# A change to a kernel

A Trainium2 kernel in raw Bass for eight cores. Each change is traced through the code before it is run; then its result is given, and at the end why.

## The inputs

From the reference program:

~~~python
kernel_name = 'mk_flamingo_gated_d2_seqx_r8_7586e9'
~~~

The reference program's inputs, by name, type and shape, before any split over the cores:

~~~text
x: float32 [64, 64, 256]
ctx_512: float32 [64, 64, 64]
g_xattn: float32 [2]
g_ffn: float32 [2]
L0_ffn_gate_w: float32 [1024, 256]
L0_ffn_gate_b: float32 [1024]
L0_ffn_val_w: float32 [1024, 256]
L0_ffn_val_b: float32 [1024]
L0_ffn_out_w: float32 [256, 1024]
L0_ffn_out_b: float32 [256]
L1_xattn_Wq: float32 [2048, 256]
L1_xattn_w_kc_q: float32 [16, 128, 192]
L1_xattn_w_kc_kv: float32 [16, 128, 64]
L1_xattn_W_qr: float32 [16, 192, 64]
L1_xattn_W_kr: float32 [16, 64, 64]
L1_xattn_Wo: float32 [256, 2048]
L1_ffn_gate_w: float32 [8, 256]
L1_ffn_gate_b: float32 [8]
L1_ffn_bias: float32 [8]
L1_ffn_w1: float32 [8, 176, 256]
L1_ffn_b1: float32 [8, 176]
L1_ffn_w2: float32 [8, 256, 176]
L1_ffn_b2: float32 [8, 256]
~~~

## The kernel

This version passes the check below. Parts that the changes do not touch are left out, as marked.

~~~python
from contextlib import ExitStack
import numpy as np
import concourse.bass as bass
from concourse import mybir
ALU = mybir.AluOpType
ACT = mybir.ActivationFunctionType
AX = mybir.AxisListType
F32 = mybir.dt.float32
F16 = mybir.dt.float16
BF16 = mybir.dt.bfloat16
U16 = mybir.dt.uint16
CORES = 8
P = 128
ALL_BATCH, SEQ, D = 64, 64, 256
BATCH = ALL_BATCH // CORES
TILES = BATCH * SEQ // P
CD = 64
EPS = 1e-5
HID = 1024
# ... lines 20 to 22 left out
PAIRS1 = HEADS1 // 2
GROUP = 4
GROUPS = HEADS1 // GROUP
EXPERTS, EH = 8, 176
EB = EXPERTS * EH // P
ROUND0 = 1536.0
MAGIC = float(2 ** 23 + 0x6600)
BIG = float(1.5 * 2 ** 23)
S_Q = 2.0 ** 6
S_K = 2.0 ** 4
S_L = 2.0 ** 6
S_P = 8.0
S_R = 2.0 ** 20
GATES = 32
WARM = 12
# ... lines 38 to 44 stand in the diff
    return {name: slice(int(a), int(b)) for name, a, b in zip(sizes, at[:-1], at[1:])}, int(at[-1])
def in_order(*stages):
    items = [(number, n, i, len(numbers)) for n, (work, numbers) in enumerate(stages) for i, number in enumerate(numbers)]
    for number, n, i, count in sorted(items):
        if count == 1:
            stages[n][0]()
        else:
            stages[n][0](i, i % 2)
def build(nc, d, out):
    with ExitStack() as ctx:
        def sb(name, shape, dt=F32):
            return ctx.enter_context(nc.sbuf_tensor(name, shape, dt))
        def sem(name):
            return ctx.enter_context(nc.semaphore(name))
        xs = sb("xs", [P, TILES, D])
# ... lines 60 to 62 left out
        khT = sb("khT", [P, BATCH, SEQ], F16)
        klT = sb("klT", [P, BATCH, SEQ], F16)
        early_at, n_early = offsets(EARLY)
        tables_at, n_tables = offsets(TABLES)
        late_at, n_late = offsets(LATE)
        halves_at, n_halves = offsets(HALVES)
        early = sb("early", [P, n_early])
        tables = sb("tables", [P, n_tables])
        late = sb("late", [P, n_late])
        halves = sb("halves", [P, n_halves], U16)
        graw, idf, rowhalf = (early[:, early_at[n]] for n in ("g", "ident", "rowhalf"))
        kvmask = early[:, early_at["kvmask"]].bitcast(F16)
        lomask = early[:, early_at["lomask"]].rearrange("p (b k) -> p b k", b=2)
        cosT, sinT, cosN, sinN = (tables[:, tables_at[n]] for n in ("cosT", "sinT", "cosN", "sinN"))
        before = late[:, late_at["before"]].rearrange("p (a b) -> p a b", a=8)
        rowsel, gb, gbias, b1c, bo = (late[:, late_at[n]] for n in ("rowsel", "gb", "gbias", "b1", "bo"))
        gwT = late[:, late_at["gwT"]].rearrange("p (c e) -> p c e", c=2)
        b2f = late[0:3 * GATES, late_at["b2"]]
        bgvf = late[0:16, late_at["bgv"]]
# ... lines 82 to 89 stand in the diff
        half = sb("half", [P, 1])
        ones_sum = sb("ones_sum", [P, P])
        gam = sb("gam", [P, 4])
        rgam = sb("rgam", [P, 4])
        wabs = sb("wabs", [P, 3])
        wgv = sb("wgv", [P, 2, 2 * HID], BF16)
        wow = sb("wow", [P, 8, D], BF16)
        bgv = sb("bgv", [6, 2 * HID], BF16)
        rcol = sb("rcol", [16, 2])
        bpart = sb("bpart", [16, 3, P], BF16)
        wA = sb("wA", [P, 2, HEADS1 * CD])
        wB = sb("wB", [P, PAIRS1, D])
        warm = wA[:, 0, 0:256].bitcast(F16)
        w1T = sb("w1T", [P, 2, EXPERTS * EH])
        w2T = sb("w2T", [P, EB, D])
        gb8 = sb("gb8", [P, EXPERTS])
        b2s = sb("b2s", [3 * GATES, 3, D], BF16)
# ... lines 107 to 113 stand in the diff
            def __init__(self, at):
                self.at = at
            def take(self, shape, dt=F32, rows=P):
                n = int(np.prod(shape))
                words = n if dt == F32 else (n + 1) // 2
                a = arena[0:rows, self.at:self.at + words]
                self.at += words + words % 2
                assert self.at <= ARENA
                if dt != F32:
                    a = a.bitcast(dt)
                names = "abcdef"[:len(shape)]
                if len(shape) > 1:
                    a = a.rearrange(f"p ({' '.join(names)}) -> p {' '.join(names)}", **dict(zip(names, shape)))
                return a
        class Norm:
            bn, agg, var, rstd, shift, xn = (sem(f"ln_{n}") for n in ("bn", "agg", "var", "rstd", "shift", "xn"))
            def __init__(self, layer, mem, scale):
                self.base = layer * TILES
# ... lines 132 to 134 left out
                self.out = mem.take([2, D])
        def stats(v, ln, x_ready, left=()):
# ... lines 137 to 152 left out
            def variance(t, p):
                v.wait_ge(ln.agg, ln.base + t + 1)
                v.tensor_scalar(ln.ve[:, p, :], ln.mv[:, p, 1:2], EPS, ln.scale ** -2, ALU.add, ALU.mult).then_inc(ln.var, 1)
            return sums, moments, variance
        def rstd(g, ln):
            def f(t, p):
# ... lines 159 to 163 left out
                g.tensor_scalar(ln.sh[:, p, :], ln.mv[:, p, 0:1], ln.rs[:, p, :], -1.0, ALU.mult, ALU.mult).then_inc(ln.shift, 1)
# ... lines 165 to 176 left out
        ld_early, ld_tables, ld_late, ld_halves, ld_x0, ld_x, ld_ctx, ld_kT, ld_kTs, ld_w0, ld_w1, ld_w2, ld_bias = (sem(f"ld_{n}") for n in (
            "early", "tables", "late", "halves", "x0", "x", "ctx", "kT", "kTs", "w0", "w1", "w2", "bias"))
        warm_done, init_done, tanh_done, gate_done, g_done = sem("warm_done"), sem("init_done"), sem("tanh_done"), sem("gate_done"), sem("g_done")
        k_hi, k_lo, b2_done, b2_joined = (sem(n) for n in ("k_hi", "k_lo", "b2_done", "b2_joined"))
        q_abs, q_sum, q_gam, q_rg, q_r1, q_r2, q_bf, q_bias = (
            sem(f"q_{n}") for n in ("abs", "sum", "gam", "rg", "r1", "r2", "bf", "bias"))
        m_ld = [sem("m_ld0"), sem("m_ld1")]
        m_ez = sem("m_ez")
        m_u, m_ue, m_v, m_ve, m_a, m_ah, m_b, m_bh = (
            sem(f"m_{n}") for n in ("u", "ue", "v", "ve", "a", "ah", "b", "bh"))
        m1 = Arena(0)
        ln1 = Norm(0, m1, S_Q)
        qA = m1.take([2, 2, 4, SEQ], F16)
        qB = m1.take([2, 2, 4, SEQ], F16)
        kA = m1.take([2, 2, 8, SEQ], F16)
        kB = m1.take([2, 2, 8, SEQ], F16)
# ... lines 193 to 198 left out
        (a_qt, a_qe, a_qb, a_ql, a_kx, a_ky, a_kb, a_p1, a_mx, a_mt, a_nm, a_s, a_exp, a_vx, a_pv, a_oe, a_o, a_rec, a_att,
         a_x, a_vz) = (sem(f"a_{n}") for n in (
             "qt", "qe", "qb", "ql", "kx", "ky", "kb", "p1", "mx", "mt", "nm", "s", "exp", "vx", "pv", "oe", "o", "rec", "att",
             "x", "vz"))
        m0 = Arena(m1.at)
        dq_in = m0.take([2, GROUP, 2, RR], rows=QC)
        et_in = m0.take([2, GROUP // 2, 2, CD])
        cq_in = m0.take([2, GROUP, 2, KD], rows=QC)
        wq_in = m0.take([2, GROUP, D])
        ckv_in = m0.take([2, GROUP, CD])
        wo_in = m0.take([2, GROUP, D])
        usb = m0.take([GROUP // 2, KD])
        vsb = m0.take([GROUP, CD])
        m3 = Arena(0)
        ln3 = Norm(2, m3, 1.0)
        xT3 = m3.take([2, 2, P])
        qa = m3.take([2, 2, PAIRS1, P], F16)
# ... lines 216 to 233 stand in the diff
        m2.at = ffn_at
        sil = m2.take([2, HID])
        val = m2.take([2, HID])
        hm = m2.take([2, HID])
        ln2 = Norm(1, m2, 1.0)
        gx = m2.take([2, 4])
        sg = m2.take([2, 2])
        xm = m2.take([2, D])
# ... lines 242 to 244 left out
        rqT = m2.take([2, P], BF16, rows=6)
        gh = m2.take([2, 4])
        hqT = m2.take([2, 8, P], BF16)
        xb = m2.take([2, D])
        (f_ab, f_c1, f_c2, f_c3, f_sc, f_xm, f_rq, f_tr, f_xe, f_gp, f_vp, f_sil, f_h, f_ha, f_h1, f_h2,
         f_hm, f_ht, f_he, f_o, f_xb, f_x) = (sem(f"f_{n}") for n in (
             "ab", "c1", "c2", "c3", "sc", "xm", "rq", "tr", "xe", "gp", "vp", "sil", "h", "ha", "h1",
             "h2", "hm", "ht", "he", "o", "xb", "x"))
        m5 = Arena(m2.at)
# ... lines 254 to 269 left out
        cT16 = m4.take([2, P], BF16, rows=3 * GATES)
        hf = m4.take([2, EB * P])
        sh4 = m4.take([2, EB * P])
        (e_tr, e_te, e_hf, e_sc, e_s1, e_rt, e_md, e_th, e_rk, e_cc, e_ct, e_cte, e_h, e_sl, e_cb2, e_y, e_x,
         e_out) = (sem(f"e_{n}") for n in (
# ... lines 275 to 277 left out
        CHUNKS4 = [(0, 4), (4, 8), (8, EB)]
# ... lines 279 to 286 left out
        def keys_high(engine, t):
            return engine.tensor_tensor(kA[:, t % 2], khT[:, bass.ts(t, 2), :].unsqueeze(2).broadcast_to([P, 2, 8, SEQ]),
                                        kvmask.unsqueeze(1).unsqueeze(3).broadcast_to([P, 2, 8, SEQ]), ALU.mult)
        block = ctx.enter_context(nc.Block())
        @block.sync
        def _(sp):
# ... lines 293 to 312 left out
            sp.dma_start(late[:, :], d["late"]).then_inc(ld_late, 16)
            sp.dma_start(halves[:, :], d["halves"]).then_inc(ld_halves, 16)
# ... lines 315 to 317 left out
            for row, part in enumerate((0, 1, 2, 0, 1, 0)):
                sp.dma_start(bgv[row:row + 1, :].rearrange("o (r n) -> o r n", r=16), bpart[:, part, :]).then_inc(ld_bias, 16)
# ... lines 320 to 322 left out
            for t in range(TILES):
                sp.wait_ge(e_x, t + 1)
                sp.dma_start(out[bass.ts(t, P), :], xs[:, t, :]).then_inc(e_out, 16)
            sp.wait_ge(e_out, 16 * TILES)
        @block.gpsimd
        def _(g):
# ... lines 329 to 339 left out
            def bias_scale():
                g.wait_ge(ld_late, 16)
                g.wait_ge(q_rg, 1)
                for k in range(2):
                    g.tensor_scalar(rcol[:, k:k + 1], rowsel[0:16, k:k + 1], rgam[0:16, k:k + 1], None, ALU.mult).then_inc(q_bias, 1)
                g.wait_ge(q_bias, 2)
                g.tensor_tensor(rcol[:, 0:1], rcol[:, 0:1], rcol[:, 1:2], ALU.add).then_inc(q_bias, 1)
                g.wait_ge(q_bias, 3)
                g.tensor_scalar(bgvf, bgvf, rcol[:, 0:1], None, ALU.mult).then_inc(q_bias, 1)
            def bias_parts(n, p):
                g.wait_ge(q_bias, 4 + 2 * n)
                g.tensor_copy(bpart[:, n, :], bgvf).then_inc(q_bias, 1)
                if n < 2:
                    g.wait_ge(q_bias, 5 + 2 * n)
                    g.tensor_tensor(bgvf, bgvf, bpart[:, n, :], ALU.subtract).then_inc(q_bias, 1)
# ... lines 355 to 360 left out
            def a_keys(t, p):
# ... lines 362 to 367 left out
                g.tensor_tensor(kB[:, p], src.unsqueeze(2).broadcast_to([P, 2, 8, SEQ]),
                                lomask.unsqueeze(3).broadcast_to([P, 2, 8, SEQ]), ALU.mult).then_inc(a_kb, 1)
            def a_values(t, p):
# ... lines 371 to 375 left out
                g.tensor_tensor(vx[:, p].rearrange("t n (k i) -> t n k i", k=2)[:, :, :, 0:8],
                                ctx2[:, bass.ts(t, 2), :].rearrange("t b (n k i) -> t (b n) k i", n=4, k=2),
                                rowhalf.unsqueeze(1).unsqueeze(3).broadcast_to([P, 8, 2, 8]),
                                ALU.mult).then_inc(a_vx, 1)
            def f_rparts(t, p):
# ... lines 381 to 386 left out
                g.tensor_tensor(rres[:, p, 0:1], r, rpart[:, p, 0:1], ALU.subtract).then_inc(f_rq, 1)
# ... lines 388 to 390 left out
                g.tensor_tensor(rres[:, p, 1:2], rres[:, p, 0:1], rpart[:, p, 3:4], ALU.subtract).then_inc(f_rq, 1)
                g.wait_ge(f_rq, 5 * t + 4)
                g.tensor_copy(rpart[:, p, 5:6], rres[:, p, 1:2]).then_inc(f_rq, 1)
            def f_round(t, p):
# ... lines 395 to 399 left out
                g.tensor_scalar(hm[:, p], val[:, p], gh[:, p, 2:3], MAGIC, ALU.mult, ALU.add).then_inc(f_hm, 1)
            def f_xbias(t, p):
                if t == 0:
                    g.wait_ge(gate_done, 2)
                g.wait_ge(a_x, t + 1)
                if t >= 2:
                    g.wait_ge(f_x, t - 1)
                g.tensor_tensor(xb[:, p], xs[:, t, :], bo, ALU.add).then_inc(f_xb, 1)
            def zero_blocks(n, p):
                tiles = bass.ts(n % 2, TILES // 2)
# ... lines 410 to 413 left out
            def router_bias():
                g.wait_ge(ld_late, 16)
                g.tensor_tensor(gb8[:, :], gb, gbias, ALU.add).then_inc(g_done, 1)
            def b2_parts(n, p):
                if n == 0:
                    g.wait_ge(ld_late, 16)
# ... lines 420 to 422 left out
                if n < 2:
                    g.wait_ge(b2_done, 2 * n + 1)
                    g.tensor_tensor(b2f, b2f, b2s[:, n, :], ALU.subtract).then_inc(b2_done, 1)
            def table(x):
                return x.unsqueeze(1).broadcast_to([P, BATCH, x.shape[1]])
            def l_keys(step, p):
                if step == 0:
                    g.wait_ge(ld_kT, 16)
                    g.wait_ge(ld_tables, 16)
                    g.tensor_tensor(kt1, kT[:, :, :], table(cosT), ALU.mult).then_inc(l_k1, 1)
                elif step == 1:
                    g.wait_ge(ld_kTs, 16)
                    g.wait_ge(ld_tables, 16)
                    g.tensor_tensor(kt2, kTs[:, :, :], table(sinT), ALU.mult).then_inc(l_k2, 1)
                else:
                    g.wait_ge(l_k1, 1)
                    g.wait_ge(l_k2, 1)
                    g.tensor_tensor(kt1, kt1, kt2, ALU.add).then_inc(l_k3, 1)
            def l_values(step, p):
                if step == 0:
# ... lines 443 to 445 left out
                    g.tensor_tensor(kt1, ctx2[:, :, :], table(cosN), ALU.mult).then_inc(l_v1, 1)
                elif step == 1:
# ... lines 448 to 450 left out
                    for h in range(2):
                        lo = slice(32 * h, 32 * h + 32)
                        hi = slice(32 - 32 * h, 64 - 32 * h)
                        last = g.tensor_tensor(kt2[:, :, lo], ctx2[:, :, hi], table(sinN[:, lo]), ALU.mult)
                    last.then_inc(l_v2, 1)
                else:
                    g.wait_ge(l_v1, 1)
                    g.wait_ge(l_v2, 1)
                    g.tensor_tensor(kt1, kt1, kt2, ALU.add).then_inc(l_v3, 1)
            def e_comb(t, p):
# ... lines 461 to 465 left out
                g.tensor_scalar(comb[:, p], th4[:, p], 1.0, None, ALU.add).then_inc(e_cc, 1)
                g.wait_ge(e_cc, 7 * t + 1)
                g.tensor_tensor(comb[:, p], comb[:, p], half4[:, p], ALU.mult).then_inc(e_cc, 1)
                g.wait_ge(e_cc, 7 * t + 2)
                g.tensor_copy(cpart[:, p, :, 0:8], comb[:, p].unsqueeze(1).broadcast_to([P, 3, EXPERTS])).then_inc(e_cc, 1)
                g.wait_ge(e_cc, 7 * t + 3)
                g.tensor_tensor(cres[:, p, 0], comb[:, p], cpart[:, p, 0, 0:8], ALU.subtract).then_inc(e_cc, 1)
                g.wait_ge(e_cc, 7 * t + 4)
                g.tensor_copy(cpart[:, p, :, 8:16], cres[:, p, 0].unsqueeze(1).broadcast_to([P, 3, EXPERTS])).then_inc(e_cc, 1)
                g.wait_ge(e_cc, 7 * t + 5)
                g.tensor_tensor(cres[:, p, 1], cres[:, p, 0], cpart[:, p, 0, 8:16], ALU.subtract).then_inc(e_cc, 1)
                g.wait_ge(e_cc, 7 * t + 6)
                g.tensor_copy(cpart[:, p, :, 16:24], cres[:, p, 1].unsqueeze(1).broadcast_to([P, 3, EXPERTS])).then_inc(e_cc, 1)
# ... lines 479 to 500 left out
        def _(a):
# ... lines 502 to 553 left out
            def f_xevac(t, p):
# ... lines 555 to 558 left out
                a.activation(xqT[:, p], bank[0][:, 0:P].bitcast(F16).rearrange("p (c n) -> p c n", c=2),
                             ACT.Copy, bias=-ROUND0)
                a.activation(rqT[:, p], bank[0][0:6, 2 * P:2 * P + P // 2].bitcast(BF16), ACT.Copy).then_inc(f_xe, 1)
            def f_silu(j):
                def f(t, p):
# ... lines 564 to 569 left out
                    a.activation(sil[:, p, j * 512:(j + 1) * 512], bank[GATE2[j]][:, :], ACT.Silu, scale=sg[:, p, 0:1]).then_inc(f_sil, 1)
                return f
            def f_hevac(t, p):
# ... lines 573 to 575 left out
                a.activation(hqT[:, p], bank[6][:, :].bitcast(F16).rearrange("p (c n) -> p c n", c=8),
# ... lines 577 to 590 left out
            def l_qevac(j):
                def f(t, p):
                    if t >= 2 and j == 0:
                        a.wait_ge(l_s, 2 * t - 2)
# ... lines 595 to 598 left out
            def l_nmax(t, p):
                a.wait_ge(l_mt, t + 1)
                if t >= 2:
                    a.wait_ge(l_s, 2 * t - 2)
                a.activation(nm3[:, p], bank[3][0:16, 0:P], ACT.Copy, scale=-1.0, bias=S_P * S_L * S_K).then_inc(l_nm, 1)
            def l_exps(b):
                def f(t, p):
                    a.wait_ge(l_s, 2 * t + b + 1)
                    if t >= 2:
                        a.wait_ge(l_pv, 2 * t + b - 3)
                    if t >= 2 and b == 0:
                        a.wait_ge(l_sum, t - 1)
                    a.activation(PT3[:, p, b], bank[4][:, :], ACT.Exp, scale=1.0 / (S_L * S_K)).then_inc(l_exp, 1)
                return f
            def l_revac(b):
                def f(t, p):
                    a.wait_ge(l_rb, 2 * t + b + 1)
                    if t:
                        a.wait_ge(l_c, 2 * t + b - 1)
                    a.activation(rb3[:, b], bank[6][:, :], ACT.Copy).then_inc(l_re, 1)
# ... lines 619 to 635 left out
            def e_silu(c):
                def f(t, p):
                    j0, j1 = CHUNKS4[c]
                    if t == 0 and c == 0:
                        a.wait_ge(ld_late, 16)
# ... lines 641 to 689 left out
        def _(pe):
# ... lines 691 to 701 left out
            def u_product(g, p):
# ... lines 703 to 707 left out
                for pair in range(GROUP // 2):
                    for c in range(2):
                        for r in range(2):
                            h = 2 * pair + r
                            last = pe.matmul(bank[2][RR * r:RR * r + RR, pair * KD:(pair + 1) * KD], dq_in[:, p, h, c, :], cq_in[:, p, h, c, :],
                                             start=(c == 0), stop=(c == 1))
                last.then_inc(m_u, 1)
            def v_product(g, p):
                pe.wait_ge(m_ue, g + 1)
                for pair in range(GROUP // 2):
                    last = pe.matmul(bank[2][:, pair * 2 * CD:(pair + 1) * 2 * CD], usb[:, pair, :],
                                     et_in[:, p, pair].rearrange("p r i -> p (r i)"), start=True, stop=True)
# ... lines 720 to 727 left out
            def b_product(g, p):
                pe.wait_ge(m_ah, g + 1)
                for h in range(GROUP):
                    r = h % 2
                    last = pe.matmul(bank[2][CD * r:CD * r + CD, (h // 2) * D:(h // 2 + 1) * D], ckv_in[:, p, h, :], wo_in[:, p, h, :],
# ... lines 733 to 763 left out
            def a_scores(j):
                def f(t, p):
# ... lines 766 to 773 left out
                    for c in range(2):
                        pair = 2 * (j % 2) + c
                        dst = bank[4 + j % 2][:, c * D:(c + 1) * D]
                        pe.matmul(dst, kA[:, p, b, 2 * pair:2 * pair + 2, :].rearrange("p k n -> p (k n)"),
                                  qA[:, p, b].rearrange("p g n -> p (g n)"), start=True, stop=False)
                        last = pe.matmul(dst, kB[0:80, p, b, 2 * pair:2 * pair + 2, :].rearrange("p k n -> p (k n)"),
# ... lines 780 to 782 left out
            def a_weighted(j):
                def f(t, p):
# ... lines 785 to 790 left out
                    for c in range(2):
                        pair = 2 * (j % 2) + c
                        dst = bank[6][32 * pair:32 * pair + 32, :].rearrange("p (g b n) -> p g b n", g=4, b=2)
                        last = pe.matmul(dst[:, :, b], vx[:, p, 4 * b + pair, :],
                                         PT1[:, p, j, c * D:(c + 1) * D].rearrange("p (g n) -> p g n", g=4), start=True, stop=True)
# ... lines 796 to 806 left out
            def f_trans(t, p):
# ... lines 808 to 811 left out
                else:
                    pe.wait_ge(ld_halves, 16)
                    pe.wait_ge(a_qe, TILES)
                    pe.wait_ge(a_ql, TILES)
                q = xm[:, p, :].bitcast(F16).rearrange("p (n two) -> p n two", two=2)[:, :, 0]
                dst = bank[0][:, 0:P].bitcast(F16)
                for c in range(2):
                    pe.transpose(dst[:, c * P:(c + 1) * P], q[:, c * P:(c + 1) * P], id16)
                pe.transpose(bank[0][0:6, 2 * P:2 * P + P // 2].bitcast(BF16), rpart[:, p, :], idb).then_inc(f_tr, 1)
            def f_prod(k, j):
                made, done, into = ((f_gp, f_sil, GATE2), (f_vp, f_h, VAL2))[k]
                def f(t, p):
# ... lines 824 to 826 left out
                    else:
                        pe.wait_ge(q_bf, k + 1)
                        pe.wait_ge(ld_bias, 96)
                        if k == 0 and j == 0:
                            pe.wait_ge(a_mx, 4 * TILES)
                        elif k == 0:
                            pe.wait_ge(a_nm, TILES)
                        else:
                            pe.wait_ge(a_exp, 4 * TILES)
                    dst = bank[into[j]][:, :]
                    cols = slice(k * HID + j * 512, k * HID + (j + 1) * 512)
                    for c in range(2):
                        pe.matmul(dst, xqT[:, p, c, :], wgv[:, c, cols], start=(c == 0), stop=False)
                    pe.matmul(dst, rqT[:, p], bgv[:, cols], start=False, stop=True).then_inc(made, 1)
                return f
            def f_htrans(t, p):
# ... lines 843 to 845 left out
                else:
                    pe.wait_ge(ld_halves, 16)
                    pe.wait_ge(a_oe, TILES)
                q = hm[:, p, :].bitcast(F16).rearrange("p (n two) -> p n two", two=2)[:, :, 0]
                dst = bank[6][:, :].bitcast(F16)
                for c in range(8):
                    last = pe.transpose(dst[:, c * P:(c + 1) * P], q[:, c * P:(c + 1) * P], id16)
                last.then_inc(f_ht, 1)
            def f_outp(t, p):
# ... lines 855 to 857 left out
                else:
                    pe.wait_ge(q_bf, 3)
                    pe.wait_ge(a_att, TILES)
                for c in range(8):
                    last = pe.matmul(bank[7][:, 0:D], hqT[:, p, c, :], wow[:, c, :], start=(c == 0), stop=(c == 7))
                last.then_inc(f_o, 1)
            def l_trans(t, p):
# ... lines 865 to 867 left out
                else:
                    pe.wait_ge(f_xe, TILES)
# ... lines 870 to 872 left out
            def l_query(j):
                def f(t, p):
# ... lines 875 to 879 left out
                    else:
                        pe.wait_ge(m_ah, GROUPS)
                        pe.wait_ge(f_sil, 2 * TILES)
                    for k in range(4):
                        pair = 4 * j + k
                        for c in range(2):
                            last = pe.matmul(bank[1][:, k * P:(k + 1) * P], wA[:, c, pair * P:(pair + 1) * P], xT3[:, p, c, :],
# ... lines 887 to 899 left out
                        for k in range(4):
                            last = pe.matmul(bank[2][64 * b:64 * b + 64, k * P:(k + 1) * P],
                                             qa[:, p, 0, 4 * j + k, 64 * b:64 * b + 64], kbd[:, t, 0, b], start=True, stop=True)
                    last.then_inc(l_p1, 1)
                return f
            def l_maxT(t, p):
                pe.wait_ge(l_mx, 2 * t + 2)
                if t:
# ... lines 908 to 913 stand in the diff
                    if b == 0:
                        pe.wait_ge(l_nm, t + 1)
                        pe.wait_ge(l_kl, 2)
                        pe.wait_ge(l_ql, 2 * t + 2)
                    if 2 * t + b:
                        pe.wait_ge(l_exp, 2 * t + b)
                    else:
                        pe.wait_ge(ld_halves, 16)
                        pe.wait_ge(f_h, 2 * TILES)
                    dst = bank[4][:, :].rearrange("p (k n) -> p k n", k=8)
                    for n, (kp, qp) in enumerate(((0, 0), (0, 1), (1, 0))):
                        pe.matmul(dst, kbd[:, t, kp, b], qa[:, p, qp, :, 64 * b:64 * b + 64], start=(n == 0), stop=False)
                    for k in range(PAIRS1):
                        last = pe.matmul(bank[4][:, 64 * k:64 * k + 64], sel1[:, k, :], nm3[:, p, 64 * b:64 * b + 64],
                                         start=False, stop=(k == PAIRS1 - 1))
                    last.then_inc(l_s, 1)
# ... lines 930 to 948 stand in the diff
                    else:
                        pe.wait_ge(f_he, TILES)
                    for k in range(PAIRS1):
                        last = pe.matmul(bank[6][:, 64 * k:64 * k + 64], selr[:, k, :], rr3[:, p, 64 * b:64 * b + 64],
                                         start=True, stop=True)
                    last.then_inc(l_rb, 1)
                return f
            def l_weighted(b):
                def f(t, p):
                    if b == 0:
                        pe.wait_ge(l_vh, 2)
                    if 2 * t + b:
                        pe.wait_ge(l_c, 2 * t + b)
                    else:
                        pe.wait_ge(f_h, 2 * TILES)
                    pe.wait_ge(l_exp, 2 * t + b + 1)
                    pe.matmul(bank[5][:, :], vbd[:, t, b], PT3[:, p, b], start=True, stop=True).then_inc(l_pv, 1)
                return f
            def l_outp(part):
                def f(t, p):
                    if part == 0:
                        pe.wait_ge(l_c, 2 * t + 2)
                        if t:
                            pe.wait_ge(l_x, t)
                        else:
                            pe.wait_ge(f_x, TILES)
                    for k in range(4 * part, 4 * part + 4):
                        last = pe.matmul(bank[7][:, 0:D], cT[:, p, k, :], wB[:, k, :], start=(k == 0), stop=(k == PAIRS1 - 1))
                    if part == 1:
                        last.then_inc(l_o, 1)
                return f
            def e_trans(t, p):
# ... lines 981 to 983 left out
                else:
                    pe.wait_ge(l_qe, 2 * TILES)
                    pe.wait_ge(l_ql, 2 * TILES)
# ... lines 987 to 989 left out
            def e_score(t, p):
# ... lines 991 to 993 left out
                else:
                    pe.wait_ge(ld_late, 16)
                    pe.wait_ge(l_mx, 2 * TILES)
                for c in range(2):
                    last = pe.matmul(bank[2][:, 0:8], xT4[:, p, c, :], gwT[:, c, :], start=(c == 0), stop=(c == 1))
                last.then_inc(e_sc, 1)
            def e_combT(t, p):
# ... lines 1001 to 1005 left out
                else:
                    pe.wait_ge(l_x, TILES)
                pe.transpose(bank[7][0:3 * GATES, 0:P // 2].bitcast(BF16), cpart[:, p].rearrange("n r e -> n (r e)"), idb).then_inc(e_ct, 1)
            def e_hid(c):
                def f(t, p):
# ... lines 1011 to 1015 left out
                    elif n4 == 0:
                        pe.wait_ge(ld_w1, 16)
                        pe.wait_ge(l_rc, TILES)
                    else:
                        pe.wait_ge(l_exp, 2 * TILES)
# ... lines 1021 to 1026 left out
            def e_spread(c):
                def f(t, p):
# ... lines 1029 to 1036 left out
                    elif n4 == 0:
                        pe.wait_ge(l_te, TILES)
                    else:
                        pe.wait_ge(l_c, 2 * TILES)
                    for j in range(j0, j1):
                        last = pe.matmul(bank[SPREAD4[(p + c) % 2]][:, (j - j0) * P:(j - j0 + 1) * P], sel3[:, j, :], cT16[0:3 * EXPERTS, p],
# ... lines 1043 to 1045 left out
            def e_outp(c):
                def f(t, p):
# ... lines 1048 to 1051 left out
                    elif c == 0:
                        pe.wait_ge(ld_w2, 16)
                        pe.wait_ge(b2_joined, 2)
                        pe.wait_ge(l_rb, 2 * TILES)
                        pe.wait_ge(l_re, 2 * TILES)
                    if c == 0:
                        pe.matmul(bank[6][:, 0:D], cT16[:, p], b2s[:, 0, :], start=True, stop=False)
                    for j in range(j0, j1):
                        last = pe.matmul(bank[6][:, 0:D], hf[:, p, j * P:(j + 1) * P], w2T[:, j, :], start=False, stop=(j == EB - 1))
# ... lines 1061 to 1120 left out
        def _(v):
# ... lines 1122 to 1127 left out
            def k_low():
                v.wait_ge(k_hi, 1)
                v.scalar_tensor_tensor(klT[0:64, :, :], kT[0:64], S_K, khT[0:64, :, :], ALU.mult, ALU.subtract).then_inc(k_lo, 1)
            def scales():
                v.wait_ge(q_sum, 1)
                v.tensor_scalar(gam[:, 0:3], bank[2][:, 0:3], 1.0 / (HID * D), 1e-5, ALU.mult, ALU.max).then_inc(q_gam, 1)
                v.wait_ge(q_gam, 1)
                v.reciprocal(rgam[:, 0:3], gam[:, 0:3]).then_inc(q_rg, 1)
            def ternary_clip(k, p):
                v.wait_ge(q_rg, 1)
                v.tensor_scalar(wraw[:, k], wraw[:, k], rgam[:, k:k + 1], 1.0, ALU.mult, ALU.min).then_inc(q_r1, 1)
            def ternary_round(k, p):
                v.wait_ge(q_r1, k + 1)
                v.tensor_scalar(wraw[:, k], wraw[:, k], -1.0, BIG, ALU.max, ALU.add).then_inc(q_r2, 1)
            def output_gates():
                v.wait_ge(tanh_done, 1)
                v.wait_ge(ld_late, 16)
                v.wait_ge(q_gam, 1)
                v.tensor_scalar(gam[:, 3:4], gam[:, 2:3], gT[:, 2:3], None, ALU.mult).then_inc(gate_done, 1)
                v.tensor_scalar(bo, bo, gT[:, 2:3], None, ALU.mult).then_inc(gate_done, 1)
                v.tensor_scalar(g3s[:, 0:1], gT[:, 1:2], 1.0, None, ALU.mult).then_inc(gate_done, 1)
                v.tensor_scalar(g3s[:, 1:2], gT[:, 3:4], 1.0, None, ALU.mult).then_inc(gate_done, 1)
# ... lines 1150 to 1154 left out
            def b2_rows():
                v.wait_ge(b2_done, 5)
                for n in (1, 2):
                    rows = slice(GATES * n, GATES * n + GATES)
                    v.tensor_copy(b2s[rows, 0, :], b2s[rows, n, :]).then_inc(b2_joined, 1)
# ... lines 1160 to 1173 left out
            def a_qlow(t, p):
# ... lines 1175 to 1177 left out
                v.tensor_tensor(qA[64:128, p].rearrange("p b g n -> p g b n"),
                                bank[0][0:64, :].rearrange("p (g b n) -> p g b n", g=4, b=2),
                                qA[0:64, p].rearrange("p b g n -> p g b n"), ALU.subtract).then_inc(a_ql, 1)
            def a_final(t, p):
# ... lines 1182 to 1186 left out
                v.reciprocal(rec, o[:, :, :, 8:9]).then_inc(a_rec, 1)
                v.wait_ge(a_rec, t + 1)
                att = att1[:, p].rearrange("p (k g) i -> p g k i", g=4)
                v.tensor_tensor(att, o[:, :, :, 0:8], rec.broadcast_to([P, 4, 8, 8]), ALU.mult).then_inc(a_att, 1)
                v.wait_ge(a_att, t + 1)
                v.scalar_tensor_tensor(xs[:, t, :], att1[:, p].rearrange("p h i -> p (h i)"), gT[:, 0:1], xs[:, t, :],
                                       ALU.mult, ALU.add).then_inc(a_x, 1)
# ... lines 1194 to 1196 left out
            def f_xclip(t, p):
                v.wait_ge(f_ab, t + 1)
                v.tensor_scalar(gx[:, p, 1:2], gx[:, p, 0:1], 1e-5, 1.0 / 127.0, ALU.max, ALU.mult).then_inc(f_c1, 1)
            def f_xscale(t, p):
# ... lines 1201 to 1203 left out
                if t >= 2:
                    v.wait_ge(f_rq, 5 * t - 5)
                    v.wait_ge(f_xm, t - 1)
                    v.wait_ge(f_sil, 2 * t - 2)
                    v.wait_ge(f_h, 2 * t - 2)
                v.reciprocal(gx[:, p, 2:3], gx[:, p, 1:2]).then_inc(f_c2, 1)
                v.tensor_scalar(sg[:, p, :], gam[:, 0:2], gx[:, p, 1:2], None, ALU.mult).then_inc(f_sc, 1)
            def f_xround(t, p):
# ... lines 1212 to 1214 left out
                v.tensor_scalar(xm[:, p, :], ln2.out[:, p, :], gx[:, p, 2:3], MAGIC, ALU.mult, ALU.add).then_inc(f_xm, 1)
            def f_value(j):
                def f(t, p):
# ... lines 1218 to 1220 left out
                    part_j = slice(j * 512, (j + 1) * 512)
                    v.wait_ge(f_sil, 2 * t + j + 1)
                    v.wait_ge(f_vp, 2 * t + j + 1)
                    v.scalar_tensor_tensor(val[:, p, part_j], bank[VAL2[j]][:, :], sg[:, p, 1:2], sil[:, p, part_j],
                                           ALU.mult, ALU.mult).then_inc(f_h, 1)
                return f
            def f_hscale(t, p):
# ... lines 1228 to 1233 left out
                v.tensor_scalar(gh[:, p, 1:2], gh[:, p, 0:1], 1e-5, 1.0 / 127.0, ALU.max, ALU.mult).then_inc(f_h1, 1)
                v.wait_ge(f_h1, t + 1)
                v.reciprocal(gh[:, p, 2:3], gh[:, p, 1:2]).then_inc(f_h2, 1)
                if t == 0:
                    v.wait_ge(gate_done, 1)
                v.tensor_scalar(gh[:, p, 3:4], gh[:, p, 1:2], gam[:, 3:4], None, ALU.mult).then_inc(f_c3, 1)
            def f_final(t, p):
                v.wait_ge(f_o, t + 1)
# ... lines 1242 to 1251 stand in the diff
            def l_max(j):
                def f(t, p):
                    if t >= 2 and j == 0:
                        v.wait_ge(l_mt, t - 1)
                    v.wait_ge(l_p1, 2 * t + j + 1)
                    v.tensor_reduce(mx3[:, p, 8 * j:8 * j + 8], bank[2][:, :].rearrange("p (k n) -> p k n", k=8),
                                    AX.X, ALU.max).then_inc(l_mx, 1)
                return f
            def l_qlow(j):
                def f(t, p):
                    v.wait_ge(l_qe, 2 * t + j + 1)
                    v.scalar_tensor_tensor(qa[:, p, 1, 4 * j:4 * j + 4].rearrange("p k n -> p (k n)"), bank[1][:, :],
                                           S_L, qa[:, p, 0, 4 * j:4 * j + 4].rearrange("p k n -> p (k n)"),
                                           ALU.mult, ALU.subtract).then_inc(l_ql, 1)
                return f
            def l_rsum(step):
                def f(t, p):
                    if step == 0:
# ... lines 1270 to 1286 stand in the diff
                    if t >= 2 and b == 0:
                        v.wait_ge(l_o, t - 1)
                    v.wait_ge(l_re, 2 * t + b + 1)
                    v.wait_ge(l_pv, 2 * t + b + 1)
                    v.scalar_tensor_tensor(cT[:, p, :, 64 * b:64 * b + 64], bank[5][:, :].rearrange("p (k n) -> p k n", k=PAIRS1),
                                           1.0 / (S_R * S_K), rb3[:, b].rearrange("p (k n) -> p k n", k=PAIRS1),
                                           ALU.mult, ALU.mult).then_inc(l_c, 1)
                return f
            def l_final(t, p):
                if t == 0:
                    v.wait_ge(gate_done, 4)
                v.wait_ge(l_o, t + 1)
                v.scalar_tensor_tensor(xs[:, t, :], bank[7][:, 0:D], g3s[:, 0:1], xs[:, t, :], ALU.mult, ALU.add).then_inc(l_x, 1)
            def e_route(t, p):
                if t == 0:
                    v.wait_ge(ld_late, 16)
# ... lines 1303 to 1306 left out
                v.tensor_tensor(sc4[:, p], bank[2][:, 0:8], gb8[:, :], ALU.add).then_inc(e_s1, 1)
# ... lines 1308 to 1313 left out
                v.tensor_tensor(eq[:, p], eq[:, p], before, ALU.mult).then_inc(e_rt, 1)
                v.wait_ge(e_rt, 7 * t + 3)
                v.tensor_tensor(gt[:, p], gt[:, p], eq[:, p], ALU.add).then_inc(e_rt, 1)
                v.wait_ge(e_rt, 7 * t + 4)
                v.tensor_reduce(rank[:, p], gt[:, p], AX.X, ALU.add).then_inc(e_rt, 1)
                v.wait_ge(e_rt, 7 * t + 5)
                v.tensor_scalar(half4[:, p], rank[:, p], 1.5, 0.5, ALU.is_lt, ALU.mult).then_inc(e_rt, 1)
                v.wait_ge(e_rt, 7 * t + 6)
                v.tensor_tensor(es4[:, p], half4[:, p], sc4[:, p], ALU.mult).then_inc(e_rt, 1)
                v.wait_ge(e_rt, 7 * t + 7)
                v.tensor_reduce(mid4[:, p], es4[:, p], AX.X, ALU.add).then_inc(e_md, 1)
# ... lines 1325 to 1327 left out
                v.tensor_scalar(dif4[:, p], sc4[:, p], mid4[:, p], None, ALU.subtract).then_inc(e_rk, 1)
            def e_scale(c):
                def f(t, p):
# ... lines 1331 to 1335 left out
                    v.tensor_tensor(hf[:, p, j0 * P:j1 * P], sh4[:, p, j0 * P:j1 * P], bank[SPREAD4[(p + c) % 2]][:, 0:(j1 - j0) * P],
                                    ALU.mult).then_inc(e_hf, 1)
                return f
            def e_final(t, p):
                v.wait_ge(e_y, 3 * t + 3)
                v.scalar_tensor_tensor(xs[:, t, :], bank[6][:, 0:D], g3s[:, 1:2], xs[:, t, :], ALU.mult, ALU.add).then_inc(e_x, 1)
            sums1, moments1, variance1 = stats(v, ln1, None)
            sums2, moments2, variance2 = stats(v, ln2, a_x)
            sums3, moments3, variance3 = stats(v, ln3, f_x, [(a_x, TILES)])
            sums4, moments4, variance4 = stats(v, ln4, l_x, [(f_x, TILES), (l_kl, 2), (l_vh, 2)])
            in_order(
# ... lines 1347 to 1363 left out
                (ternary_clip, (46, 47, 53)),
                (ternary_round, (48, 49, 57)),
                (moments2, (50, 68, 71, 90)),
                (variance2, (52, 69, 72, 91)),
                (f_xmax, (62, 73, 76, 94)),
                (f_xclip, (63, 74, 78, 95)),
                (f_xscale, (64, 75, 83, 96)),
                (f_xround, (65, 77, 84, 97)),
# ... lines 1372 to 1378 stand in the diff
                (moments3, (100, 109, 119, 127)),
                (variance3, (101, 110, 120, 128)),
                (l_qlow(0), (114, 124, 135, 148)),
                (l_max(0), (121, 130, 140, 150)),
                (l_qlow(1), (122, 132, 143, 155)),
                (l_max(1), (123, 133, 145, 157)),
                (l_rsum(0), (136, 152, 164, 178)),
                (l_rsum(1), (137, 153, 165, 179)),
# ... lines 1387 to 1398 left out
def packed(sizes, parts, dtype):
    at, n = offsets(sizes)
    whole = np.zeros((P, n), dtype)
    for name, part in parts.items():
        part = np.asarray(part)
        whole[:part.shape[0], at[name]] = part.reshape(part.shape[0], -1)
    return whole
def constants():
    r = np.arange(P)
    one16, oneb = np.uint16(0x3C00), np.uint16(0x3F80)
    heads = ((r[:, None] % 64) // 8 == np.arange(8)[None, :]).astype(np.uint16)
    early = dict(ident=np.eye(P, dtype=np.float32),
                 kvmask=(one16 * heads).view(np.float32),
                 rowhalf=(r[:, None] // 64 == np.arange(2)[None, :]).astype(np.float32))
    lomask = np.zeros((P, 2, 8), np.float32)
# ... lines 1414 to 1418 left out
    f = np.float32
    inv = (f(1.0) / np.power(f(10000.0), np.arange(0, CD, 2, dtype=f) / f(CD), dtype=f)).astype(f)
    freqs = np.arange(SEQ, dtype=f)[:, None] * inv[None, :]
    sin = np.repeat(np.sin(freqs), 2, axis=-1).astype(f)
    cos = np.repeat(np.cos(freqs), 2, axis=-1).astype(f)
    sign = np.where(np.arange(CD) < CD // 2, -1, 1).astype(f)
    def both(a):
        return (S_K * np.tile(a, (2, 1))).astype(f)
    tables = dict(cosN=both(cos), sinN=both(sin * sign), cosT=both(cos.T), sinT=both((sin * sign).T))
    late = {}
# ... lines 1429 to 1445 stand in the diff
           L1_ffn_gate_w, L1_ffn_gate_b, L1_ffn_bias, L1_ffn_w1, L1_ffn_b1, L1_ffn_w2, L1_ffn_b2):
    import concourse.bacc as bacc
    from concourse.bass_utils import run_bass_kernel_spmd
    def rows(a):
        return np.broadcast_to(np.asarray(a)[None, :], (P, len(a)))
    def heads(a, *order):
        a = np.asarray(a).transpose(0, *order)
        return a.reshape(GROUPS, GROUP, *a.shape[1:]).swapaxes(1, 2)
    early, tables, late, halves = constants()
    early["g"] = rows(np.concatenate([np.asarray(g_xattn), np.asarray(g_ffn)]))
    late.update(
        gb=rows(L1_ffn_gate_b), gbias=rows(L1_ffn_bias), b1=np.asarray(L1_ffn_b1).reshape(EB, P).T,
        gwT=np.asarray(L1_ffn_gate_w).T.reshape(2, P, EXPERTS).transpose(1, 0, 2), bo=rows(L0_ffn_out_b),
        b2=np.tile(np.concatenate([np.asarray(L1_ffn_b2)] * 3 + [np.zeros((GATES - 3 * EXPERTS, D), np.float32)]), (3, 1)),
        bgv=np.concatenate([np.asarray(L0_ffn_gate_b), np.asarray(L0_ffn_val_b)]).reshape(16, P))
# ... lines 1461 to 1463 left out
    whole = dict(
        early=packed(EARLY, early, np.float32), tables=packed(TABLES, tables, np.float32), late=packed(LATE, late, np.float32), halves=packed(HALVES, halves, np.uint16),
        w0=np.stack([columns(L0_ffn_gate_w), columns(L0_ffn_val_w), columns(L0_ffn_out_w)]),
        Wq=heads(np.asarray(L1_xattn_Wq).reshape(HEADS1, KD, D), 1, 2), Dq=heads(np.asarray(L1_xattn_W_qr).reshape(HEADS1, 2, QC, RR), 2, 1, 3), ET=heads(L1_xattn_W_kr, 2, 1).reshape(GROUPS, RR, GROUP // 2, 2, CD).swapaxes(2, 3),
        Cq=heads(np.asarray(L1_xattn_w_kc_q).reshape(HEADS1, KD, 2, QC), 3, 2, 1),
        Ckv=heads(L1_xattn_w_kc_kv, 1, 2), Wo=heads(np.asarray(L1_xattn_Wo).T.reshape(HEADS1, KD, D), 1, 2),
        w1T=np.asarray(L1_ffn_w1).reshape(EXPERTS * EH, D).T.reshape(2, P, EXPERTS * EH).transpose(1, 0, 2),
        w2T=np.asarray(L1_ffn_w2).transpose(0, 2, 1).reshape(EB, P, D).transpose(1, 0, 2),
    )
    whole = {k: np.ascontiguousarray(v) for k, v in whole.items()}
    x = np.asarray(x).reshape(CORES, TILES, P, D).transpose(0, 2, 1, 3)
    ctx = np.asarray(ctx_512)
    per_core = []
    for core in range(CORES):
        ctx_core = ctx[core * BATCH:(core + 1) * BATCH]
        ctxT = ctx_core.transpose(2, 0, 1)
        own = dict(x=x[core], ctx=np.tile(ctx_core.transpose(1, 0, 2), (2, 1, 1)), kT=np.tile(ctxT, (2, 1, 1)),
                   kTs=np.tile(np.concatenate([ctxT[CD // 2:], ctxT[:CD // 2]]), (2, 1, 1)))
# ... lines 1482 to 1485 left out
    out = nc.dram_tensor("out", (TILES * P, D), F32, kind="ExternalOutput").ap()
    build(nc, d, out)
    got = run_bass_kernel_spmd(nc, per_core, core_ids=list(range(CORES)))
    return np.concatenate([r["out"] for r in got.results]).reshape(ALL_BATCH, SEQ, D)
~~~

## The check

Each version is built for the chip and then run in the instruction-level simulator with its race detector on. The run must end, and the outputs must be finite and agree with the reference within bounds. A version can fail by a data race, a semaphore race, a deadlock, NaN or inf, wrong values, a read of memory that it has not written, or a refusal by the build. The simulator fills memory that was never written with NaN and refuses most reads of bytes that still belong to an earlier tile.

## Change 1, to the kernel above

~~~diff
--- before.py
+++ after.py
@@ -38,7 +38,7 @@
 EARLY = dict(g=4, ident=P, kvmask=4, rowhalf=2, lomask=16)
 TABLES = dict(cosT=SEQ, sinT=SEQ, cosN=CD, sinN=CD)
 LATE = dict(before=64, rowsel=2, gb=EXPERTS, gbias=EXPERTS,
-            b1=EB, gwT=2 * EXPERTS, bo=D, b2=D, bgv=P, cnt=PAIRS1 * 16)
+            b1=EB, gwT=2 * EXPERTS, bo=D, b2=D, bgv=P, cnt=PAIRS1 * 32, lowrow=1)
 HALVES = dict(id16=P, idb=P, sel1=PAIRS1 * P, selr=PAIRS1 * P, sel3=EB * P)
 def offsets(sizes):
     at = np.cumsum([0] + list(sizes.values()))
@@ -82,8 +82,9 @@
         id16 = halves[:, halves_at["id16"]].bitcast(F16)
         idb = halves[:, halves_at["idb"]].bitcast(BF16)
         sel1 = halves[0:16, halves_at["sel1"]].bitcast(BF16).rearrange("p (a b) -> p a b", a=PAIRS1)
-        selr = halves[0:48, halves_at["selr"]].bitcast(F16).rearrange("p (a b) -> p a b", a=PAIRS1)
+        selr = halves[:, halves_at["selr"]].bitcast(F16).rearrange("p (a b) -> p a b", a=PAIRS1)
         sel3 = halves[0:24, halves_at["sel3"]].bitcast(BF16).rearrange("p (a b) -> p a b", a=EB)
+        lowrow = late[:, late_at["lowrow"]]
         cnt = late[:, late_at["cnt"]].rearrange("p (a b) -> p a b", a=PAIRS1)
         gT = sb("gT", [P, 4])
         g3s = sb("g3s", [P, 2])
@@ -107,7 +108,7 @@
         cpart = sb("cpart", [P, 2, 3, GATES], BF16)
         kbd = sb("kbd", [P, TILES, 2, 2, P], F16)
         vbd = sb("vbd", [P, TILES, 2, P])
-        ARENA = 30128
+        ARENA = 29504
         arena = sb("arena", [P, ARENA])
         bank = [ctx.enter_context(nc.psum_tensor(f"bank{i}", [P, 512], F32)) for i in range(8)]
         class Arena:
@@ -216,18 +217,19 @@
         mx3 = m3.take([2, HEADS1])
         nm3 = m3.take([2, P], BF16, rows=16)
         PT3 = m3.take([2, 2, 512])
-        rs3 = m3.take([2, P], rows=16)
-        rr3 = m3.take([2, P], F16, rows=48)
+        rs3 = m3.take([2, P])
+        rh3 = m3.take([2, P], F16)
+        rr3 = m3.take([2, P], F16)
         rb3 = m3.take([2, 512])
         assert m3.at <= m1.at
         m3.at = m1.at
         cT = m3.take([2, PAIRS1, P])
         (l_tr, l_te, l_qa, l_qe, l_ql, l_bz, l_k1, l_k2, l_k3, l_kh, l_kl, l_v1, l_v2, l_v3, l_vh, l_p1, l_mx, l_mt,
-         l_nm, l_s, l_exp, l_pv, l_sum, l_rc, l_rh, l_rl, l_rb, l_re, l_c, l_o, l_x,
-         l_z) = (sem(f"l_{n}") for n in (
+         l_nm, l_s, l_exp, l_pv, l_sum, l_rc, l_rh, l_rl, l_rb, l_re, l_c, l_o,
+         l_x) = (sem(f"l_{n}") for n in (
              "tr", "te", "qa", "qe", "ql", "bz", "k1", "k2", "k3", "kh", "kl", "v1", "v2", "v3", "vh", "p1", "mx",
              "mt", "nm", "s", "exp", "pv", "sum", "rc", "rh", "rl", "rb", "re", "c",
-             "o", "x", "z"))
+             "o", "x"))
         m2 = Arena(max(m0.at, m3.at))
         ffn_at = m2.at
         wraw = m2.take([3, 8 * D])
@@ -908,6 +910,8 @@
                     pe.wait_ge(l_nm, t)
                 else:
                     pe.wait_ge(f_sil, 2 * TILES)
+                if t >= 2:
+                    pe.wait_ge(l_rc, t - 1)
                 pe.transpose(bank[3][0:16, 0:P], mx3[:, p], idf).then_inc(l_mt, 1)
             def l_scores(b):
                 def f(t, p):
@@ -930,19 +934,20 @@
                 return f
             def l_sums(t, p):
                 pe.wait_ge(l_exp, 2 * t + 2)
+                pe.wait_ge(l_nm, min(t + 2, TILES))
                 if t:
                     pe.wait_ge(l_rc, t)
                 else:
                     pe.wait_ge(ld_late, 16)
                 for b in range(2):
                     for k in range(PAIRS1):
-                        last = pe.matmul(bank[3][32:48, 64 * b:64 * b + 64], cnt[:, k, :], PT3[:, p, b, 64 * k:64 * k + 64],
-                                         start=(k == 0), stop=(k == PAIRS1 - 1))
+                        rows = slice(32 * (k % 4), 32 * (k % 4) + 32)
+                        last = pe.matmul(bank[3][rows, P + 64 * b:P + 64 * b + 64], cnt[:, k, :], PT3[:, p, b, 64 * k:64 * k + 64],
+                                         start=(k < 4), stop=(k >= 4))
                 last.then_inc(l_sum, 1)
             def l_recips(b):
                 def f(t, p):
                     if b == 0:
-                        pe.wait_ge(l_rh, t + 1)
                         pe.wait_ge(l_rl, t + 1)
                     if 2 * t + b:
                         pe.wait_ge(l_re, 2 * t + b)
@@ -1242,10 +1247,6 @@
                 v.wait_ge(f_xb, t + 1)
                 v.wait_ge(f_c3, t + 1)
                 v.scalar_tensor_tensor(xs[:, t, :], bank[7][:, 0:D], gh[:, p, 3:4], xb[:, p], ALU.mult, ALU.add).then_inc(f_x, 1)
-            def l_zero():
-                v.wait_ge(a_x, TILES)
-                for p in range(2):
-                    v.memset(rr3[:, p], 0.0).then_inc(l_z, 1)
             def l_keys_low(r, p):
                 v.wait_ge(l_kh, r + 1)
                 v.tensor_tensor(key_blocks(1, r), own_rows(kt1, r), key_blocks(0, r), ALU.subtract).then_inc(l_kl, 1)
@@ -1270,17 +1271,17 @@
                         if t >= 2:
                             v.wait_ge(l_rl, t - 1)
                         v.wait_ge(l_sum, t + 1)
-                        v.reciprocal(rs3[:, p], bank[3][32:48, 0:P]).then_inc(l_rc, 1)
+                        v.reciprocal(rs3[:, p], bank[3][:, P:2 * P]).then_inc(l_rc, 1)
                     elif step == 1:
                         v.wait_ge(l_rc, t + 1)
+                        v.tensor_copy(rh3[:, p], rs3[:, p]).then_inc(l_rh, 1)
+                    else:
+                        v.wait_ge(l_rh, t + 1)
                         if t == 0:
-                            v.wait_ge(l_z, 2)
+                            v.wait_ge(ld_late, 16)
                         if t >= 2:
                             v.wait_ge(l_rb, 2 * t - 2)
-                        v.tensor_scalar(rr3[0:16, p], rs3[:, p], S_R, None, ALU.mult).then_inc(l_rh, 1)
-                    else:
-                        v.wait_ge(l_rh, t + 1)
-                        v.scalar_tensor_tensor(rr3[32:48, p], rs3[:, p], S_R, rr3[0:16, p], ALU.mult, ALU.subtract).then_inc(l_rl, 1)
+                        v.scalar_tensor_tensor(rr3[:, p], rh3[:, p], lowrow, rs3[:, p], ALU.mult, ALU.add).then_inc(l_rl, 1)
                 return f
             def l_context(b):
                 def f(t, p):
@@ -1372,7 +1373,6 @@
                 (b2_rows, (66,)),
                 (f_value(0), (81, 88, 102, 111)),
                 (f_value(1), (82, 92, 103, 112)),
-                (l_zero, (86,)),
                 (f_hscale, (87, 93, 104, 113)),
                 (f_final, (98, 106, 116, 125)),
                 (sums3, (99, 108, 118, 126)),
@@ -1429,17 +1429,23 @@
     late["before"] = np.broadcast_to((np.arange(8)[None, :] < np.arange(8)[:, None]).astype(f), (P, 8, 8))
     late["rowsel"] = (r[:16, None] // 8 == np.arange(2)[None, :]).astype(f)
     sel1 = np.zeros((16, PAIRS1, P), np.uint16)
-    cnt = np.zeros((P, PAIRS1, 16), np.float32)
+    selr = np.zeros((P, PAIRS1, P), np.uint16)
+    cnt = np.zeros((P, PAIRS1, 32), np.float32)
     for pair in range(PAIRS1):
+        group, at = 32 * (pair % 4), 2 * (pair // 4)
         for k in range(2):
             sel1[2 * pair + k, pair, 64 * k:64 * k + 64] = 1
-            cnt[64 * k:64 * k + 64, pair, 2 * pair + k] = 1
+            for row in (at + k, at + k + 4):
+                selr[group + row, pair, 64 * k:64 * k + 64] = 1
+                cnt[64 * k:64 * k + 64, pair, row] = 1.0 / S_R
+    cnt[0:64, 0:4, 8:] = 1.0 / S_R
+    late["cnt"] = cnt
+    late["lowrow"] = np.where((r % 32 >= 4) & (r % 32 < 8), -1.0, 0.0).astype(np.float32)[:, None]
     unit = np.arange(EB * P) // EH
     sel3 = np.tile((unit[None, :] == np.arange(8)[:, None]).astype(np.uint16).reshape(8, EB, P), (3, 1, 1))
     eye = np.eye(P, dtype=np.uint16)
-    halves = dict(id16=eye * one16, idb=eye * oneb, sel1=sel1 * oneb, selr=np.concatenate([sel1, np.zeros_like(sel1), sel1]) * one16,
+    halves = dict(id16=eye * one16, idb=eye * oneb, sel1=sel1 * oneb, selr=selr * one16,
                   sel3=sel3 * oneb)
-    late["cnt"] = cnt
     return early, tables, late, halves
 def kernel(x, ctx_512, g_xattn, g_ffn, L0_ffn_gate_w, L0_ffn_gate_b, L0_ffn_val_w, L0_ffn_val_b, L0_ffn_out_w,
            L0_ffn_out_b, L1_xattn_Wq, L1_xattn_w_kc_q, L1_xattn_w_kc_kv, L1_xattn_W_qr, L1_xattn_W_kr, L1_xattn_Wo,
~~~

### Trace

1. Hunks in order.
- `LATE`: `cnt` grows from 8·16 to 8·32 words, and a one-word `lowrow` is added.
- Views: `selr` takes all 128 partitions, and `lowrow` is a [128,1] view of `late`.
- `ARENA`: 30128 becomes 29504.
- m3: `rs3` and `rr3` take 128 rows, and `rh3` is new. Semaphore `l_z` goes.
- `l_maxT`: new wait on `l_rc` for t >= 2.
- `l_sums`: new wait on `l_nm`. Output moves within bank 3, to all four quadrants, columns 128:256.
- `l_recips`: the `l_rh` wait goes.
- `l_zero` and its slot 86 are deleted.
- `l_rsum`: 128-row reciprocal, fp16 copy, masked subtract.
- `constants`: new `selr`, `cnt` and `lowrow`.

2. Sizes. `mx3` is transposed into 16 rows, so HEADS1 = 16 and PAIRS1 = 8; TILES = 8·64/128 = 4. `late` grows 129 words (516 B) and the arena shrinks 624 words (2496 B), so SBUF use falls. m3 after `ln3` takes 512 + 2048 + 32 + 128 + 2048 + 256 + 128 + 128 + 1024 = 6304 words, which is 128 more than before. Does `assert m3.at <= m1.at` hold? m1 shows 512 + 512 + 1024 + 1024 = 3072 plus takes at lines 193 to 198, which are left out. `PT1` alone has four 512-wide slices in each of two buffers (4096 words if fp32). `m3.at = m1.at` then resets the pointer, so nothing above moves. The takes at lines 254 to 269 are left out, so the peak against 29504 cannot be formed; no printed line contradicts it.

3. Do the new sums give all 128 rows a value? For k = 0..3, `start=(k < 4)` opens one group in quadrant k; for k = 4..7 the same quadrant k%4 is accumulated and stopped. The Trainium skill's PSUM page says a first matmul clears bits over its bank and the quadrants it writes, so start at k = 1 leaves quadrant 0's open group alone. Then b = 1, k = 0 clears quadrant 0's bits again, but b = 0 is complete and its data stays. Each output is 32 rows starting at 0, 32, 64 or 96, with K = 128: legal column tiles, and no two row tiles meet.

4. Values. Pair 5: group 32, at 2. It fills `cnt` columns 2, 3, 6, 7, and pair 1 fills 0, 1, 4, 5 of the same quadrant. Pair 1 starts with zeros in rows 2, 3, 6, 7 and pair 5 adds there. Are rows 8..31 zero, so that the reciprocal gives inf? `cnt[0:64, 0:4, 8:] = 1.0 / S_R` puts the first head's sum there, which is positive. Every row is therefore nonzero and finite.

5. `reciprocal` of sum/2^20 gives 2^20/sum, the value formerly made by multiplying by `S_R`. The row maximum contributes about e^8 ≈ 2981, so the value is about 350 or less, within fp16. `rh3` is its fp16 rounding. `(rh3 * lowrow) + rs3`: rows 0–3 have factor 0, so the output rounds to the high part; rows 4–7 have −1, so it is rs3 − high, the low part. `selr` has ones at rows at+k and at+k+4 of the pair's group, so the product is high + low for each head. Unused rows are finite and meet zeros, so no NaN enters.

6. Operands. `scalar_tensor_tensor` takes two SBUF tensors and a pointer scalar all starting at partition 0, with a pointer on the same quadrant. The reciprocal has one PSUM input. `lowrow` is read after `v.wait_ge(ld_late, 16)` at t = 0. `cnt` is covered by the wait in `l_sums`, and `selr` by the `ld_halves` wait earlier on PE in `l_scores`.

7. Bank 3 now has three engines in quadrant 0: PE transposes and sums, ACT `l_nmax` reads, DVE reciprocal. The skill forbids any two engines in one bank × quadrant together. Hand run:
- maxT(0), nmax(0); maxT(1) waits l_nm >= 1; nmax(1).
- sums(0) waits l_nm >= 2, so both reads are over; rc(0) follows l_sum >= 1.
- maxT(2) waits l_rc >= 1; nmax(2); sums(1) waits l_nm >= 3 and l_rc >= 1; rc(1).
- maxT(3) waits l_rc >= 2; nmax(3); sums(2) waits l_nm >= 4; rc(2).
- sums(3) waits l_nm >= min(5, 4) = 4 and l_rc >= 3; rc(3).

Each neighbouring pair on different engines has a wait between them, so bank 3 is a single chain.

8. Before and after the layer: maxT(0) waits `f_sil, 2 * TILES`, which covers every quadrant of the gate bank, and sums(0) follows through nmax. `e_hid` waits `l_rc, TILES`, and rc(3) implies nmax(3).

9. Can the chain deadlock? maxT(2) needs sums(0) earlier on PE. On DVE, rc(0) is slot 136 and `l_max(1)` for t = 2 is slot 145; maxT(2) needs l_mx >= 6. Had PE put maxT(2) before sums(0), the old kernel would already have stuck, so that order is proved. Likewise rc(1) at 152 is before 157, which settles maxT(3) against sums(1).

10. The converse: sums(t) now needs maxT(t+1) earlier on PE and nmax(t+1) reachable on ACT. DVE runs `l_max(1)` of t+1 at 133, 145, 157, before rc(t) at 136, 152, 164, so DVE does not block it. The PE and ACT slot lists are left out; the DVE spacing agrees with the required order without proving it.

11. Buffer reuse. `rs3` at t >= 2 waits l_rl >= t−1, after both readers of t−2. `rh3` is read by step 2 of t−2, covered by that same wait on DVE. `rr3` waits l_rb >= 2t−2, which is recips b = 1 of t−2. Step 2 reads `rs3` after the l_rc wait in step 1.

12. The removed waits. `l_rh` on PE: `rr3` is now written only by the step that raises `l_rl`, which `l_recips` waits on. `l_zero` held a_x >= TILES before overwriting m1 bytes; `sums3` at slot 99 carries `[(a_x, TILES)]` in its `left` list, before slot 136. Shifted `rb3` is written by ACT after l_rb, hence after l_rl and that DVE point. All of `rr3` is written, so no memset is needed.

13. Forecast. The riskiest new access is the full-height reciprocal and sums in bank 3 beside the transposes. `pe.wait_ge(l_nm, min(t + 2, TILES))` with `pe.wait_ge(l_rc, t - 1)` closes it. Remaining doubt lies in the unseen PE and ACT slots and the arena peak. A pass is expected.

Verdict before the run: it passes the check (chance of passing: 86 in 100).

### Result

The version passed the check.

## Why change 1 passed

A near version failed with a data race:

~~~text
PsumBankConflict: PSUM bank conflict (core 0): Activation READ(bank3) and the earlier PE WRITE(bank3) both use PSUM bank 3, partitions 0-31, and nothing orders them: the earlier instruction is PE instruction #507 and engine Activation is only synchronized with PE instructions through #494.
Prior Instruction I-1541 :  PE Matmult out=[dt.float32@bank3_set+192:[[512, 32], [1, 64]]] in=[dt.float32@arena_set+4022:[[29504, 128], [1, 64]], dt.float32@late_set+877:[[1006, 128], [1, 32]]] start_tensor_calc=False stop_tensor_calc=True tile_size=(128, 32) tile_position=(0, 0) 
[cut]
~~~

From that version to this one:

~~~diff
--- before.py
+++ after.py
@@ -911,4 +911,6 @@
                 else:
                     pe.wait_ge(f_sil, 2 * TILES)
+                if t >= 2:
+                    pe.wait_ge(l_rc, t - 1)
                 pe.transpose(bank[3][0:16, 0:P], mx3[:, p], idf).then_inc(l_mt, 1)
             def l_scores(b):
@@ -933,9 +935,9 @@
             def l_sums(t, p):
                 pe.wait_ge(l_exp, 2 * t + 2)
+                pe.wait_ge(l_nm, min(t + 2, TILES))
                 if t:
                     pe.wait_ge(l_rc, t)
                 else:
                     pe.wait_ge(ld_late, 16)
-                    pe.wait_ge(f_sil, 2 * TILES)
                 for b in range(2):
                     for k in range(PAIRS1):
~~~

The change puts the row sums in all four quadrants of bank 3, at columns 128 to 255: `bank[3][rows, P + 64 * b:P + 64 * b + 64]`. Quadrant 0 of that bank also holds the transposes `bank[3][0:16, 0:P]`, which ScalarE reads in `l_nmax`. Disjoint columns do not help: the PSUM page of the Trainium skill forbids two engines on one bank × quadrant at once, reads included.

The easiest break is an `l_nmax` read against sums matmuls. In the near version the `l_mt` increment of transpose t+1 tells ScalarE nothing about sums(t), which PE issues after it, and nothing keeps sums(t) behind the read of t+1. The message shows this: an Activation READ of bank 3 against a PE write at `bank3_set+192`, partitions 0-31 (b = 1, quadrant 0), with Activation synchronized only through PE #494, not #507.

The second of the two added waits closes it. `pe.wait_ge(l_nm, min(t + 2, TILES))` holds sums(t) until the read of t+1 is over. `pe.wait_ge(l_rc, t - 1)` orders another pair, the VectorE reciprocal and a later transpose: it holds transpose t until the reciprocal of t-2, and so sums(t-2), is done; `l_mt` then carries that to ScalarE. The dropped `f_sil` wait is implied by transpose 0 and `l_nm`.

On a chip. No chip run of this version is shown, and a pass in the simulator leaves that open.

The trace in hindsight. The forecast was right. Step 7 decided it: its hand run of bank 3, from transpose 0 to the reciprocal of tile 3, matches the printed waits, and the near version's message shows the conflict those waits prevent. Step 9 is sound: maxT(2) waits for `l_mx` at 6, which DVE raises in slot 145, after the reciprocal in slot 136 that waits for sums(0), so the other order would have stuck the old kernel too. The converse order on PE and ACT rested on left-out slot lists, as step 10 admits; the run's ending settles that, and the build settles the arena peak left open in step 2.

To carry over. When matmul output moves into a PSUM bank × quadrant that another engine also reads, check that in each adjacent pair of accesses by different engines the later one waits for the earlier, even at disjoint columns.
